# A change to a kernel

A Trainium2 kernel in Tile. Each change is traced through the code before it is run; then its result is given, and at the end why.

## The inputs

From the reference program:

~~~python
kernel_name = 'mk_conv_attn_hybrid_d2_conv_nchw384_2a8d00'
~~~

The reference program's inputs, by name, type and shape:

~~~text
x: float32 [8, 384, 32, 32]
L0_conv_qkv_w: float32 [384, 1152]
L0_conv_qkv_b: float32 [1152]
L0_conv_proj_w: float32 [384, 384]
L0_conv_proj_b: float32 [384]
L0_conv_mlp_w1: float32 [2, 192]
L0_conv_mlp_b1: float32 [192]
L0_conv_mlp_w2: float32 [192, 8]
L0_conv_mlp_b2: float32 [8]
L1_attn_qkv_w: float32 [1152, 384]
L1_attn_proj_w: float32 [384, 384]
L1_attn_proj_b: float32 [384]
L1_ffn_W1: float32 [1536, 384]
L1_ffn_b1: float32 [1536]
L1_ffn_W2: float32 [384, 1536]
L1_ffn_b2: float32 [384]
~~~

## The kernel

This version passes the check below. Parts that the changes do not touch are left out, as marked.

~~~python
from contextlib import ExitStack
import concourse.bass as bass
import concourse.tile as tile
from concourse import bass_isa, mybir
from concourse._compat import with_exitstack
from concourse.bass import ts
from concourse.masks import make_identity
F32 = mybir.dt.float32
F32R = mybir.dt.float32r
AF = mybir.ActivationFunctionType
ALU = mybir.AluOpType
AX = mybir.AxisListType
PSUM = bass.MemoryType.PSUM
DRAM = bass.MemoryType.DRAM
P = 128
QP = P // 2
B, C, IH, IW = 8, 384, 32, 32
N = IH * IW
KC = C // P
MT = N // P
HALF = 512
NH = N // HALF
H0, D0 = 8, 48
S0 = 64
NP0 = H0 // 2
# ... lines 26 to 30 left out
GW = 2 * IH - QROWS
GROUPS = 32
H1, D1 = 6, 64
NP1 = H1 // 2
# ... lines 35 to 40 left out
LAG = 2
class _Later:
    def __init__(self):
        self.due = []
    def after(self, steps, work):
        self.due.append([steps, work])
# ... lines 47 to 56 left out
def _pipeline(units, first, second):
    held = []
    for u in units:
        held.append((u, first(u)))
        if len(held) > LAG:
            second(*held.pop(0))
    for h in held:
        second(*h)
def _layer0(tc, ins, x1, flag):
    nc = tc.nc
    x = ins["x"]
    with ExitStack() as ctx:
        const = ctx.enter_context(tc.tile_pool(name="a_const", bufs=1))
        xp = ctx.enter_context(tc.tile_pool(name="a_x", bufs=1))
        qkp = ctx.enter_context(tc.tile_pool(name="a_qk", bufs=NP0))
        ep = ctx.enter_context(tc.tile_pool(name="a_e", bufs=9))
        small = ctx.enter_context(tc.tile_pool(name="a_small", bufs=2))
        dram = ctx.enter_context(tc.tile_pool(name="a_dram", bufs=2, space=DRAM))
        ps = ctx.enter_context(tc.tile_pool(name="a_ps", bufs=4, space=PSUM))
        def mm2(name):
            return ps.tile([P, NH, HALF], F32, tag="p", name=name)
        def etile(name, shape=(P, N)):
            return ep.tile(list(shape), F32, tag="e", name=name)
        def flat2(t):
            return t.rearrange("p h q -> p (h q)")
        later = _Later()
        rsqrt = const.tile([P, 1], F32, tag="rsqrt", name="rsqrt")
        over = const.tile([P, 1], F32, tag="over", name="over")
        nc.gpsimd.memset(rsqrt, -0.5)
        nc.gpsimd.memset(over, -1.0)
# ... lines 87 to 89 left out
        def backwards(last, *dims):
            dims = [(1, n) if isinstance(n, int) else n for n in dims]
            return bass.AP(last.tensor, last.offset, [last.ap[0]] + [[-s, n] for s, n in dims])
        QT, QN = 32, 2 * HALF
        rel = etile("rel")
# ... lines 95 to 106 left out
        with nc.allow_non_contiguous_dma(reason="a bias, once"):
# ... lines 108 to 113 left out
        table = dram.tile([H0, NREL], F32, tag="table", name="table", bufs=1)
        def load(b):
            t = xp.tile([P, KC, N], F32, tag="xn", name=f"xn{b}")
# ... lines 117 to 122 left out
        bqk = const.tile([P, 2, NP0], F32, tag="bqk", name="bqk")
        bv = const.tile([P, C], F32, tag="bv", name="bv")
        wp = const.tile([P, NP0, C], F32, tag="wp", name="wp")
# ... lines 126 to 130 left out
        def load_weights_qk():
# ... lines 132 to 136 left out
            with nc.allow_non_contiguous_dma(reason="a bias, once"):
                for j in range(2):
                    nc.sync.dma_start(
                        bqk[j * S0 : j * S0 + D0],
                        bass.AP(
                            qkv_b.tensor, qkv_b.offset + j * D0, [[1, D0], [C, 2], [2 * D0, NP0]]
                        ),
                    )
        def load_weights_v_out():
            nc.sync.dma_start(wv, qkv_w[:, 2 * C : 3 * C].rearrange("(k p) c -> p k c", p=P))
            nc.sync.dma_start(bv, qkv_b[2 * C : 3 * C].partition_broadcast(P))
            pw = ins["L0_conv_proj_w"]
            for j in range(2):
                nc.sync.dma_start(
                    wp[j * S0 + SP : (j + 1) * S0],
                    bass.AP(
                        pw.tensor, pw.offset + j * D0 * C, [[C, D0], [2 * D0 * C, NP0], [1, C]]
                    ),
                )
            with nc.allow_non_contiguous_dma(reason="a bias, once"):
                nc.sync.dma_start(bp, ins["L0_conv_proj_b"].rearrange("(k p) -> p k", p=P))
        oT = const.tile([P, NP0, N], F32, tag="oT", name="oT")
        sums = const.tile([P, B, NP0, 2 * N // P], F32, tag="sums", name="sums")
        grow = const.tile([P, H0, GW, IW], F32, tag="grow", name="grow")
        WR = GW // 4
        def hidden(r):
            hids = {}
            for k in range(2):
                for a in range(2):
# ... lines 166 to 172 left out
                    hid = etile(f"hid{r}{k}{a}", (HC, 2, HALF))
# ... lines 174 to 179 left out
        def table_part(r, hids):
# ... lines 181 to 187 left out
            part = etile(f"part{r}", (P, HALF))
# ... lines 189 to 196 left out
        def grow_part(h, c):
            run = (WR - 1) * RW + IW
            wide = etile(f"wide{h}_{c}", (P, WR, RW))
# ... lines 200 to 211 left out
        def group_norm(b, xn):
# ... lines 213 to 222 left out
            def gather():
                with nc.allow_non_contiguous_dma(reason="statistics"):
# ... lines 225 to 232 left out
            def scatter():
                nc.vector.bn_aggr(mv, gs)
                nc.gpsimd.tensor_scalar(mv[:, 1:2], mv[:, 1:2], 1e-5, 0.0, ALU.add, ALU.add)
                nc.gpsimd.tensor_tensor(mv[:, 1:2], mv[:, 1:2], rsqrt[:GROUPS], ALU.pow)
# ... lines 237 to 239 left out
                nc.gpsimd.tensor_copy(of, mv.unsqueeze(1).to_broadcast([GROUPS, C // GROUPS, 2]))
                with nc.allow_non_contiguous_dma(reason="statistics"):
# ... lines 242 to 246 left out
            def apply(engine=nc.gpsimd):
                for k in range(KC):
                    engine.tensor_scalar(
# ... lines 250 to 254 left out
        def project_qk(b, xn):
            qk = {}
            for pair in range(NP0):
                t = qkp.tile([P, 2, N], F32, tag="qk", name=f"qk{b}_{pair}")
                qk[pair] = t
                for s in range(2):
# ... lines 261 to 278 left out
                    later.step()
            return qk
        def project_v(b, xn):
            for m2 in range(MT // 2):
# ... lines 283 to 295 left out
                later.step()
        acc = {}
        def scores(b, qk, u, weigh):
# ... lines 299 to 311 left out
            for j in range(2):
                e = etile(f"e{b}_{pair}_{h}_{m2}_{j}")
# ... lines 314 to 318 left out
                nc.scalar.activation(e, e, AF.Exp)
                es.append(e)
            if finish is not None:
                finish()
            return es
        def weigh(b, u, es):
            pair, h, m2 = u
            if m2 == 0:
                acc[b, pair] = mm2(f"o{b}_{pair}_{h}")
            po = acc[b, pair]
            for i in range(2):
                for r in range(2):
                    keys = ts(r, QP)
                    for j in range(2):
                        nc.tensor.matmul(
                            po[ts(j, S0), r], v[keys, 2 * m2 + i, 2 * pair + j, :],
                            es[j][keys, ts(i, HALF)], start=(m2 == 0 and i == 0),
                            stop=(m2 == MT // 2 - 1 and i == 1),
                        )
            if m2 < MT // 2 - 1:
                return None
            o = oT[:, pair, ts(h, HALF)]
            nc.scalar.copy(o, po[:, 0])
            def finish():
                nc.vector.tensor_add(o, po[:, 1], o)
                if h == NH - 1:
                    divide(b, pair)
            return finish
        def divide(b, pair):
            o = oT[:, pair]
            sd = dram.tile([2, N], F32, tag="sd", name=f"sd{b}_{pair}")
            rd = dram.tile([2, N], F32, tag="rd", name=f"rd{b}_{pair}")
            mine = sums[:, b, pair]
            inv = small.tile([P, 2 * N // P], F32, tag="inv", name=f"inv{b}_{pair}")
            for j in range(2):
                nc.sync.dma_start(sd[j : j + 1], oT[j * S0 : j * S0 + 1, pair])
            with nc.allow_non_contiguous_dma(reason="sums"):
                nc.sync.dma_start(mine, sd.rearrange("j (p c) -> (j p) c", c=2 * N // P))
# ... lines 357 to 363 stand in the diff
            later.after(3, spread)
        def project_out(b, apart=False):
            res, pps = [], [None] * KC
            for m in range(KC):
                res.append(etile(f"res{b}_{m}"))
                nc.sync.dma_start(res[m], x[b, ts(m, P)].rearrange("p h w -> p (h w)"))
            def products(m, pairs):
                if pps[m] is None:
                    pps[m] = mm2(f"pp{b}_{m}")
                for k in pairs:
                    for h in range(NH):
                        nc.tensor.matmul(
                            pps[m][:, h], wp[:, k, ts(m, P)], oT[:, k, ts(h, HALF)],
                            start=(k == 0), stop=(k == NP0 - 1),
                        )
            if apart:
                for m in range(KC):
                    products(m, range(NP0 - 1))
                later.finish()
            for m in range(KC):
                products(m, range(NP0 - 1, NP0) if apart else range(NP0))
                nc.vector.scalar_tensor_tensor(
                    res[m], flat2(pps[m]), bp[:, m : m + 1], res[m], ALU.add, ALU.add
                )
                nc.sync.dma_start(x1[b][ts(m, P), :], res[m])
        units = [
            (pair, h, m2) for pair in range(NP0) for h in range(NH) for m2 in range(MT // 2)
        ]
        with tc.manual_schedule():
            stages = group_norm(0, first)
            for stage in stages[:3]:
                stage()
            hids = [hidden(r) for r in range(2)]
            load_weights_qk()
            stages[3]()
            for r in range(2):
                table_part(r, hids[r])
            stages[4](nc.vector)
            load_weights_v_out()
            parts = [(h, c) for h in range(H0) for c in range(4)]
            def grow_parts(n):
                for _ in range(n):
                    grow_part(*parts.pop(0))
            for i in range(12):
                later.after(i + 1, lambda i=i: grow_parts(3 if i < 8 else 2))
            qk = project_qk(0, first)
            project_v(0, first)
            for b in range(B):
                held = []
                for i, u in enumerate(units):
                    done = held.pop(0) if len(held) == LAG else None
                    held.append(
                        (u, scores(b, qk, u, lambda: weigh(b, *done) if done else None))
                    )
                    if i == 1 and b + 1 < B:
                        xn = load(b + 1)
                        for at, stage in zip((5, 6, 7, 10, 13), group_norm(b + 1, xn)):
                            later.after(at, stage)
                    if i == 3 and b > 0:
                        project_out(b - 1)
                    later.step()
                if b + 1 < B:
                    qk = project_qk(b + 1, xn)
                for done in held:
                    finish = weigh(b, *done)
                    if finish is not None:
                        finish()
                if b + 1 < B:
# ... lines 432 to 438 stand in the diff
        nc.vector.tensor_scalar(good, good, -1.0, 1.0, ALU.mult, ALU.add)
        bad = const.tile([P, 1], F32, tag="bad", name="bad")
        worst = const.tile([P, 1], F32, tag="worst", name="worst")
        nc.vector.tensor_reduce(bad, good, AX.X, ALU.max)
        nc.gpsimd.partition_all_reduce(worst, bad, P, bass_isa.ReduceOp.max)
        nc.vector.tensor_copy(flag, worst)
def _layer0_shifted(tc, ins, x1):
    nc = tc.nc
    x = ins["x"]
    with ExitStack() as ctx:
        const = ctx.enter_context(tc.tile_pool(name="g_const", bufs=1))
        ident = const.tile([P, P], F32, tag="ident", name="ident")
        make_identity(nc, ident)
        gn_eps = const.tile([P, 1], F32, tag="gn_eps", name="gn_eps")
        nc.vector.memset(gn_eps, 1e-5)
        gmat = const.tile([P, KC, C], F32, tag="gmat", name="gmat")
        nc.sync.dma_start(gmat, ins["gmat"].rearrange("(k p) c -> p k c", p=P))
        wqk = const.tile([P, KC, 2, H0, S0], F32, tag="wqk", name="wqk")
        wv = const.tile([P, KC, C], F32, tag="wv", name="wv")
        bqk = const.tile([P, 2, NP0], F32, tag="bqk", name="bqk")
        bv = const.tile([P, C], F32, tag="bv", name="bv")
        wp = const.tile([P, NP0, C], F32, tag="wp", name="wp")
        bp = const.tile([P, KC], F32, tag="bp", name="bp")
        nc.gpsimd.memset(wqk, 0.0)
        nc.gpsimd.memset(bqk, 0.0)
        nc.gpsimd.memset(wp, 0.0)
        qkv_w, qkv_b = ins["L0_conv_qkv_w"], ins["L0_conv_qkv_b"]
        for k in range(KC):
            for s in range(2):
                nc.sync.dma_start(
                    wqk[:, k, s, :, 0:D0],
                    qkv_w[ts(k, P), ts(s, C)].rearrange("p (h d) -> p h d", d=D0),
                )
        nc.sync.dma_start(wv, qkv_w[:, 2 * C : 3 * C].rearrange("(k p) c -> p k c", p=P))
        nc.sync.dma_start(bv, qkv_b[2 * C : 3 * C].partition_broadcast(P))
        for h in range(H0):
# ... lines 475 to 479 left out
        with nc.allow_non_contiguous_dma(reason="a bias, once"):
# ... lines 481 to 483 left out
        xp = ctx.enter_context(tc.tile_pool(name="g_x", bufs=1))
        one = ctx.enter_context(tc.tile_pool(name="g_one", bufs=1))
        two = ctx.enter_context(tc.tile_pool(name="g_two", bufs=2))
        sp = ctx.enter_context(tc.tile_pool(name="g_s", bufs=4))
        small = ctx.enter_context(tc.tile_pool(name="g_small", bufs=4))
        ps_s = ctx.enter_context(tc.tile_pool(name="g_ps_s", bufs=2, space=PSUM))
        ps_t = ctx.enter_context(tc.tile_pool(name="g_ps_t", bufs=2, space=PSUM))
        ps_m = ctx.enter_context(tc.tile_pool(name="g_ps_m", bufs=2, space=PSUM))
# ... lines 492 to 495 left out
        def load(b):
            t = xp.tile([P, KC, N], F32, tag="x", name="x")
            nc.sync.dma_start(t, x[bass.ds(b, 1)].rearrange("o (k p) h w -> p (o k) (h w)", p=P))
            return t
        def group_norm(b, xt, xn):
            stats = small.tile([P, KC, NH, 6], F32, tag="gst", name=f"gst")
            mv = small.tile([P, KC, 2], F32, tag="gmv", name=f"gmv")
            for k in range(KC):
                for h in range(NH):
                    nc.vector.bn_stats(stats[:, k, h, :], xt[:, k, ts(h, HALF)])
# ... lines 506 to 528 left out
            nc.vector.reciprocal(rstd, rstd)
            for k in range(KC):
                nc.vector.tensor_scalar(
                    xn[:, k, :], xt[:, k, :], gmean[:, k : k + 1], rstd[:, k : k + 1],
# ... lines 533 to 547 left out
        def project_qk(b, pair, xn):
            qk = two.tile([P, 2, N], F32, tag="qk", name=f"qk{pair}")
# ... lines 550 to 567 left out
        def batch(b, xt):
            xn = one.tile([P, KC, N], F32, tag="xn", name=f"xn")
            group_norm(b, xt, xn)
            project_v(b, xn)
            oT = one.tile([P, NP0, N], F32, tag="oT", name=f"oT")
            qks, pts = {}, {}
            def scores(u):
# ... lines 575 to 581 left out
                s = ps_s.tile([P, N], F32, tag="s", name="s" + name)
# ... lines 583 to 587 left out
                e = sp.tile([P, N], F32, tag="e", name="e" + name)
# ... lines 589 to 597 left out
                nc.scalar.activation(e, e, AF.Exp, bias=nmx, accum_out=den)
                rden = small.tile([P, 1], F32, tag="rden", name="rden" + name)
                nc.vector.reciprocal(rden, den)
                nc.gpsimd.tensor_scalar(e, e, rden, 1.0, ALU.mult, ALU.mult)
                return e
            def weigh(u, e):
# ... lines 604 to 627 left out
                nc.scalar.copy(oT[rows, pair, ts(q2, 2 * P)], po[rows, 0 : 2 * P])
            units = [
                (pair, q2, j, i)
                for pair in range(NP0) for q2 in range(MT // 2) for j in range(2) for i in range(2)
            ]
            _pipeline(units, scores, weigh)
            for h in range(NH):
                for m in range(KC):
                    pp = mm(f"pp{h}_{m}")
                    for k in range(NP0):
                        nc.tensor.matmul(
                            pp, wp[:, k, ts(m, P)], oT[:, k, ts(h, HALF)],
                            start=(k == 0), stop=(k == NP0 - 1),
                        )
                    xs = xt[:, m, ts(h, HALF)]
                    nc.vector.scalar_tensor_tensor(xs, pp, bp[:, m : m + 1], xs, ALU.add, ALU.add)
            nc.sync.dma_start(x1[bass.ds(b, 1)].rearrange("o (k p) n -> p (o k) n", p=P), xt)
        with tc.For_i(0, B, 1) as b:
            batch(b, load(b))
def _relative_bias(tc, ins, grow):
    nc = tc.nc
    with ExitStack() as ctx:
        once = ctx.enter_context(tc.tile_pool(name="r_once", bufs=1))
        pool = ctx.enter_context(tc.tile_pool(name="r_pool", bufs=2))
        psum = ctx.enter_context(tc.tile_pool(name="r_psum", bufs=2, space=PSUM))
        dram = ctx.enter_context(tc.tile_pool(name="r_dram", bufs=1, space=DRAM))
# ... lines 654 to 660 left out
        with nc.allow_non_contiguous_dma(reason="a bias, once"):
            nc.sync.dma_start(b1, ins["L0_conv_mlp_b1"].rearrange("(k p) -> p k", p=HC))
        nc.sync.dma_start(w2, ins["L0_conv_mlp_w2"].rearrange("(k p) h -> p k h", p=HC))
        nc.sync.dma_start(b2, ins["L0_conv_mlp_b2"].unsqueeze(1))
        table = once.tile([H0, NREL], F32, tag="table", name="table")
        for at in range(0, NREL, HALF):
            n = min(HALF, NREL - at)
            hid = pool.tile([HC, 2, HALF], F32, tag="hid", name=f"hid{at}")
            for k in range(2):
                ph = psum.tile([HC, HALF], F32, tag="ph", name=f"ph{at}_{k}")
                nc.tensor.matmul(
                    ph[:, :n], w1[:, ts(k, HC)], rel[:, at : at + n], start=True, stop=True
                )
                nc.scalar.activation(hid[:, k, :n], ph[:, :n], AF.Gelu, bias=b1[:, k : k + 1])
            pb = psum.tile([H0, HALF], F32, tag="pb", name=f"pb{at}")
            for k in range(2):
                nc.tensor.matmul(
                    pb[:, :n], w2[:, k, :], hid[:, k, :n], start=(k == 0), stop=(k == 1)
                )
            nc.vector.tensor_scalar_add(table[:, at : at + n], pb[:, :n], b2)
        flat = dram.tile([H0, NREL], F32, tag="flat", name="flat")
        nc.sync.dma_start(flat, table)
        run = (GW - 1) * RW + IW
        for h in range(H0):
            wide = pool.tile([P, GW, RW], F32, tag="wide", name=f"wide{h}")
            src = flat[h : h + 1, :]
            for dy in range(QROWS):
                nc.sync.dma_start(
                    wide[ts(dy, IW)].rearrange("p w c -> p (w c)")[:, :run],
                    bass.AP(src.tensor, src.offset + dy * RW, [[1, IW], [1, run]]),
                )
            last = wide[:, GW - 1, IW - 1 : IW]
            nc.vector.tensor_copy(
                grow[:, h], bass.AP(last.tensor, last.offset, [last.ap[0], [-RW, GW], [-1, IW]])
            )
def _layer1(tc, ins, x1, out):
    nc = tc.nc
    with ExitStack() as ctx:
        const = ctx.enter_context(tc.tile_pool(name="b_const", bufs=1))
# ... lines 700 to 706 stand in the diff
        ps = ctx.enter_context(tc.tile_pool(name="b_ps", bufs=4, space=PSUM))
        def mm2(name):
            return ps.tile([P, NH, HALF], F32, tag="p", name=name)
        def wtile(name, shape=(P, N)):
            return work.tile(list(shape), F32, tag="w", name=name)
        def flat2(t):
            return t.rearrange("p h q -> p (h q)")
        def load(b):
            t = xp.tile([P, KC, N], F32, tag="x", name=f"bx{b}")
            nc.sync.dma_start(t, x1[b].rearrange("(k p) n -> p k n", p=P))
            return t
        def chunked(name, cols):
            t = const.tile([P, ins[name].shape[0] // P, cols], F32, tag=name, name=name)
            nc.sync.dma_start(t, ins[name].rearrange("(k p) c -> p k c", p=P))
            return t
        def per_partition(name):
            n = ins[name].shape[0] // P
            t = const.tile([P, n], F32, tag=name, name=name)
            with nc.allow_non_contiguous_dma(reason="a bias, once"):
                nc.scalar.dma_start(t, ins[name].rearrange("(k p) -> p k", p=P))
            return t
        wqkv = chunked("L1_attn_qkv_wT", 3 * C)
        first = load(0)
        wp = chunked("L1_attn_proj_wT", C)
        w1 = const.tile([P, KC, FF], F32R, tag="w1", name="w1")
        w2 = const.tile([P, FC, C], F32R, tag="w2", name="w2")
        bp = per_partition("L1_attn_proj_b")
# ... lines 734 to 742 stand in the diff
        nc.vector.memset(heads, 0.0)
        for j in range(2):
            nc.vector.memset(heads[ts(j, D1), ts(j, 16)], 1.0)
        v = const.tile([P, MT, C], F32, tag="v", name="v")
        def center():
            for at, n in ((0, 2 * HALF), (2 * HALF, 3 * C - 2 * HALF)):
                pm = mm2(f"cm{at}")
                for h in range(-(-n // HALF)):
                    w = min(HALF, n - h * HALF)
                    for k in range(KC):
                        cols = slice(at + h * HALF, at + h * HALF + w)
                        nc.tensor.matmul(
                            pm[:, h, :w], ones, wqkv[:, k, cols], start=(k == 0), stop=(k == KC - 1)
                        )
                mean = wtile(f"cmean{at}")
                nc.scalar.activation(mean[:, :n], flat2(pm)[:, :n], AF.Copy, scale=1.0 / C)
                for k in range(KC):
                    w = wqkv[:, k, at : at + n]
                    nc.vector.tensor_sub(w, w, mean[:, :n])
            for k in range(KC):
                w = wqkv[:, k, 0 : 2 * C].rearrange("p (h d) -> p h d", d=D1)
                hm = small.tile([P, 2 * H1], F32, tag="hm", name=f"hm{k}")
                nc.vector.tensor_reduce(hm, w, AX.X, ALU.add)
                nc.vector.tensor_scalar_mul(hm, hm, 1.0 / D1)
                nc.vector.tensor_sub(w, w, hm.unsqueeze(2).to_broadcast([P, 2 * H1, D1]))
        def square(name, xt, k):
            sq = wtile(f"tsq{name}_{k}")
            nc.scalar.activation(sq, xt[:, k], AF.Square)
            return sq
        def token_sums(name, xt, sqs):
            pst = mm2("ts" + name)
            for k in range(KC):
                for i, s in enumerate((xt[:, k], sqs[k])):
                    for h in range(NH):
                        nc.tensor.matmul(
# ... lines 778 to 780 left out
            rows = wtile("tr" + name, (P, HALF))
            nc.scalar.copy(rows, pst[:, 0])
            d = dram.tile([4, HALF], F32, tag="ts", name="td" + name)
            nc.sync.dma_start(d, rows[0:P:32])
            c = small.tile([P, 2, MT], F32, tag="tc", name="tc" + name)
            with nc.allow_non_contiguous_dma(reason="statistics"):
                nc.sync.dma_start(
                    c, bass.AP(d.tensor, d.offset, [[MT, P], [N, 2], [1, MT]])
                )
            return c
        def token_stats(name, c):
# ... lines 792 to 797 left out
            nc.gpsimd.tensor_tensor(var, var, rsqrt.to_broadcast([P, MT]), ALU.pow)
        def project_qk(b, pair, s, xt, dst, sq, step=True):
            pq = mm2(f"pq{b}_{pair}_{s}")
            for k in range(KC):
                for h in range(NH):
                    nc.tensor.matmul(
                        pq[:, h], wqkv[:, k, s * C + pair * P : s * C + (pair + 1) * P],
                        xt[:, k, ts(h, HALF)], start=(k == 0), stop=(k == KC - 1),
                    )
            def take():
                t = qkp.tile([P, N], F32, tag="qk", name=f"qk{b}_{pair}_{s}")
# ... lines 809 to 816 left out
                q = wtile(f"qsq{b}_{pair}_{s}")
# ... lines 818 to 822 left out
            later.step()
        def head_sums(b, pair, sq, d):
# ... lines 825 to 831 left out
            rows = wtile(f"hr{b}_{pair}", (P, HALF))
            nc.scalar.copy(rows, pst[:, 0])
            nc.sync.dma_start(d[pair], rows[0:P:16])
        def normalise_qk(b, pair, qk, d, kc, steps):
            c = small.tile([P, 8 * HALF // P], F32, tag="hc", name=f"hc{b}_{pair}")
            r = dram.tile([8, HALF], F32, tag="hi", name=f"hi{b}_{pair}")
            def spread(t):
                return t.rearrange("r q -> (r q)").rearrange("(p c) -> p c", p=P)
            with nc.allow_non_contiguous_dma(reason="statistics"):
                nc.sync.dma_start(c, spread(d[pair]))
                nc.gpsimd.tensor_scalar(c, c, D1**0.5 / (D1 - 1), 0.0, ALU.mult, ALU.add)
                nc.gpsimd.tensor_tensor(c, c, rsqrt.to_broadcast(list(c.shape)), ALU.pow)
                nc.sync.dma_start(spread(r), c)
# ... lines 845 to 852 left out
            def apply():
                rq = wtile(f"rq{b}_{pair}")
                for j in range(2):
                    nc.sync.dma_start(
                        rq[ts(j, D1)].rearrange("p (h q) -> p h q", h=NH),
                        bass.AP(
                            r.tensor, r.offset + j * HALF, [[0, D1], [2 * HALF, NH], [1, HALF]]
                        ),
                    )
                later.after(
                    steps[1], lambda: nc.vector.tensor_mul(qk[pair, 0], qk[pair, 0], rq)
                )
            later.after(steps[0], apply)
        def project_v(b, xt, m2, c=None):
            pv = mm2(f"pv{b}_{m2}")
            for i in range(2):
                for k in range(KC):
                    nc.tensor.matmul(
                        pv[:, i, 0:C],
                        xt[:, k].rearrange("c (p m) -> c m p", m=MT)[:, 2 * m2 + i],
                        wqkv[:, k, 2 * C : 3 * C], start=(k == 0), stop=(k == KC - 1),
                    )
            if c is None:
# ... lines 876 to 880 left out
            later.step()
# ... lines 882 to 884 left out
        def sign_weights(name, w):
# ... lines 886 to 890 left out
            def load():
                for g in range(NG):
                    raw.append(wtile(f"raw{name}{g}", (P, chunks, size)))
# ... lines 894 to 910 left out
        def scores(b, qk, kc, u, weigh):
            pair, h, m2 = u
            s = [mm2(f"s{b}_{pair}_{h}_{m2}_{j}") for j in range(2)]
            for i in range(2):
                for c in range(2):
                    for j in range(2):
                        rows = ts(j, D1)
# ... lines 918 to 924 left out
            for j in range(2):
                e = wtile(f"e{b}_{pair}_{h}_{m2}_{j}")
                for i in range(2):
                    m = 2 * m2 + i
                    nc.scalar.activation(
                        e[:, ts(i, HALF)], s[j][:, i], AF.Exp, scale=kc[:, pair, j, m : m + 1]
                    )
                es.append(e)
            if finish is not None:
                finish[0]()
            for j, e in enumerate(es):
                if m2 == 0:
                    total[j] = e
                elif m2 == 1:
                    t = wtile(f"t{b}_{pair}_{h}_{j}")
                    nc.vector.tensor_add(t, total[j], e)
                    total[j] = t
                else:
                    nc.vector.tensor_add(total[j], total[j], e)
                if m2 == MT // 2 - 1:
                    if h == 0:
                        folded[pair, j] = wtile(f"f{b}_{pair}_{j}")
                    t = total[j]
                    nc.vector.tensor_add(
                        folded[pair, j][:, ts(h, HALF)], t[:, 0:HALF], t[:, HALF:N]
                    )
            if finish is not None:
                finish[1]()
            return es
        def weigh(b, oT, u, es):
            pair, h, m2 = u
            if m2 == 0:
                acc[pair] = mm2(f"o{b}_{pair}_{h}")
            po = acc[pair]
            for i in range(2):
                for r in range(2):
                    keys = ts(r, QP)
                    for j in range(2):
                        at = pair * P + j * D1
                        nc.tensor.matmul(
                            po[ts(j, D1), r], v[keys, 2 * m2 + i, at : at + D1],
                            es[j][keys, ts(i, HALF)], start=(m2 == 0 and i == 0),
                            stop=(m2 == MT // 2 - 1 and i == 1),
                        )
            if m2 < MT // 2 - 1:
                return None
            o = oT[:, pair, ts(h, HALF)]
            return (
                lambda: nc.scalar.copy(o, po[:, 0]),
                lambda: nc.vector.tensor_add(o, po[:, 1], o),
            )
# ... lines 976 to 982 stand in the diff
                    nc.tensor.matmul(
                        pst[ts(2 * j + h, 32), 0], ones[:, 0:32], folded[pair, j][:, ts(h, HALF)],
                        start=True, stop=True,
                    )
            rows = wtile(f"sr{b}_{pair}", (P, HALF))
            nc.scalar.copy(rows, pst[:, 0])
            sd = dram.tile([4, HALF], F32, tag="sd", name=f"sd{b}_{pair}")
            rd = dram.tile([2, N], F32, tag="rd", name=f"rd{b}_{pair}")
            inv = small.tile([P, 2 * N // P], F32, tag="inv", name=f"inv{b}_{pair}")
            def spread(t):
                return t.rearrange("a q -> (a q)").rearrange("(p c) -> p c", p=P)
# ... lines 994 to 1008 stand in the diff
                for m in range(KC):
                    if len(pps) <= m:
                        pps.append(mm2(f"pp{b}_{m}"))
                    for k in pairs:
                        for h in range(NH):
                            nc.tensor.matmul(
                                pps[m][:, h], wp[:, k, ts(m, P)], oT[:, k, ts(h, HALF)],
                                start=(k == 0), stop=(k == NP1 - 1),
                            )
                    if NP1 - 1 in pairs:
                        nc.vector.scalar_tensor_tensor(
                            xt[:, m], flat2(pps[m]), bp[:, m : m + 1], xt[:, m], ALU.add, ALU.add
                        )
                        then(m)
        def store(b, xt, k):
            nc.sync.dma_start(out[b, ts(k, P)].rearrange("p h w -> p (h w)"), xt[:, k])
        def layer_norm(b, xt, c):
            high = wide.tile([P, KC, N], F32R, tag="o", name=f"un{b}")
            parts = []
            token_stats(f"f{b}", c)
            nc.gpsimd.tensor_mul(c[:, 0], c[:, 0], c[:, 1])
            r = dram.tile([2, N], F32, tag="lr", name=f"lr{b}")
            with nc.allow_non_contiguous_dma(reason="statistics"):
                nc.sync.dma_start(bass.AP(r.tensor, r.offset, [[MT, P], [N, 2], [1, MT]]), c)
            shift, scale = wtile(f"ls{b}"), wtile(f"lc{b}")
            nc.sync.dma_start(scale, r[1].partition_broadcast(P))
            nc.sync.dma_start(shift, r[0].partition_broadcast(P))
            un = [wtile(f"un{b}_{k}") for k in range(KC)]
            def scaled(k):
                nc.vector.tensor_mul(un[k], xt[:, k], scale)
            def shifted(k):
                nc.vector.tensor_sub(un[k], un[k], shift)
                nc.scalar.copy(high[:, k], un[k])
            def low(k):
                t = work.tile([P, N], F32R, tag="w", name=f"lun{b}_{k}")
                nc.vector.tensor_sub(t, un[k], high[:, k].bitcast(F32))
                parts.append((high[:, k], t))
# ... lines 1046 to 1060 left out
        def quant_scale(top):
            nc.vector.tensor_scalar_add(top, top, QEPS)
            nc.vector.reciprocal(top, top)
            nc.vector.tensor_scalar_mul(top, top, QB)
        def evict(y, py, bias, parts, m, engine):
            if engine is nc.scalar:
# ... lines 1067 to 1072 left out
        def feed_forward_1(b, un, between):
# ... lines 1074 to 1087 left out
            for m in range(FC):
# ... lines 1089 to 1091 left out
                y = wtile(f"y1_{b}_{m}")
                evict(y, py[m], b1, parts, m, nc.scalar)
                y1.append(y)
                later.step()
# ... lines 1096 to 1099 left out
            return y1, top
        class Supply:
            def __init__(self, b, ys, r):
                self.b, self.ys, self.r = b, ys, r
                self.parts = {}
            def gelu(self, k):
                if k < FC:
                    nc.scalar.activation(self.ys[k], self.ys[k], AF.Gelu, scale=self.r)
            def split(self, k):
                if k >= FC:
                    return
                y = self.ys[k]
                high = work.tile([P, N], F32R, tag="w", name=f"hy{self.b}_{k}")
                low = work.tile([P, N], F32R, tag="w", name=f"ly{self.b}_{k}")
                nc.vector.tensor_scalar_min(high, y, QTOP)
                nc.vector.scalar_tensor_tensor(
                    low, y, QTOP, high.bitcast(F32), ALU.min, ALU.subtract
                )
                self.parts[k] = high, low
        def feed_forward_2(b, supply, between, xt):
            py = [mm2(f"y2p{b}_{m}") for m in range(KC)]
            def products(k, m):
                for i in range(2):
                    for h in range(NH):
                        nc.tensor.matmul(
                            py[m][:, h], w2[:, k, ts(m, P)], supply.parts[k][i][:, ts(h, HALF)],
                            start=(k == 0 and i == 0), stop=(k == FC - 1 and i == 1),
                        )
            for k in range(FC):
                supply.split(k + 1)
                supply.gelu(k + 2)
                if k < FC - 2:
                    for m in range(KC):
                        products(k, m)
                between(k)
                later.step()
# ... lines 1136 to 1141 stand in the diff
                evict(y2[:, m], py[m], b2, parts, m, nc.vector if m == 1 else nc.scalar)
            top = largest(f"2_{b}", parts)
            def add(k):
                if k == 0:
                    quant_scale(top)
                nc.vector.tensor_scalar(y2[:, k], y2[:, k], top, QTOP, ALU.mult, ALU.min)
                nc.vector.scalar_tensor_tensor(
                    xt[:, k], y2[:, k], -QTOP, xt[:, k], ALU.max, ALU.add
                )
                store(b, xt, k)
            for k in range(KC):
# ... lines 1153 to 1159 stand in the diff
            def head(pair, *steps):
                head_sums(b, pair, sq, d)
                normalise_qk(b, pair, qk, d, kc, steps)
            for pair in range(NP1):
                for s in range(2):
                    project_qk(b, pair, s, xt, qk, sq)
                    if (pair, s) == (0, 1):
                        token_stats(f"a{b}", tk)
                    if s == 0 and pair > 0:
                        head(pair - 1, 2, 1)
            for work in rest:
                work()
# ... lines 1172 to 1179 stand in the diff
            return small.tile([P, NP1, 2, MT], F32, tag="kc", name=f"kc{b}")
        units = [
            (pair, h, m2) for pair in range(NP1) for h in range(NH) for m2 in range(MT // 2)
        ]
        with tc.manual_schedule():
            center()
            xt = first
            for name, w, at, totals, means, signs in (
                ("L1_ffn_W1T", w1, 1, (4, 4, 4, 5, 5), 6, (7, 7, 8, 8, 9)),
                ("L1_ffn_W2T", w2, 4, (7, 7, 8, 8, 9), 10, (11, 13, 15, 17, 19)),
            ):
                stages = sign_weights(name, w)
                later.after(at, stages[0])
                later.after(means, stages[2])
                for g in range(NG):
                    later.after(totals[g], lambda g=g, stages=stages: stages[1](g))
                    later.after(signs[g], lambda g=g, stages=stages: stages[3](g))
            qk, kc = attention_inputs(0, xt)
            behind = None
            for b in range(B):
                assert B // NG == 1
                ffn, more = b < NG, b + 1 < B
                oT = None
                held = []
                for i, u in enumerate(units):
                    done = held.pop(0) if len(held) == LAG else None
                    held.append(
# ... lines 1207 to 1213 stand in the diff
                            behind()
                            behind = None
                        oT = wide.tile([P, KC, N], F32, tag="o", name=f"oT{b}")
                        ahead = load(b + 1) if more else None
# ... lines 1218 to 1238 stand in the diff
                else:
                    nqk, sq, d, nkc = {}, {}, head_rows(b + 1), kc_tile(b + 1)
                    sqs = [square(f"a{b + 1}", ahead, k) for k in range(KC)]
                    def project(pair, s, step=True):
                        return project_qk(b + 1, pair, s, ahead, nqk, sq, step)
                    def normalise(pair, *steps):
                        normalise_qk(b + 1, pair, nqk, d, nkc, steps)
# ... lines 1246 to 1255 stand in the diff
                    fc = token_sums(f"f{b}", xt, fsq)
                    un, normal = layer_norm(b, xt, fc)
                    tk = token_sums(f"a{b + 1}", ahead, sqs)
                    project(0, 1)
                    project(1, 0)
                    head_sums(b + 1, 0, sq, d)
                    take = project(1, 1, step=False)
                    normal()
                    take()
                    def between_1():
                        head_sums(b + 1, 1, sq, d)
                        normalise(0, 5, 6)
                        normalise(1, 6, 6)
                    supply = Supply(b, *feed_forward_1(b, un, between_1))
                    supply.gelu(0)
                    supply.gelu(1)
                    take = project(2, 0, step=False)
                    supply.split(0)
                    take()
                    project(2, 1)
                    def between_2(k):
                        if k == 0:
                            head_sums(b + 1, 2, sq, d)
                            normalise(2, 6, 3)
                        elif k == 4:
                            token_stats(f"a{b + 1}", tk)
                        elif k > 4 and (k - 5) % 2 == 0:
                            scale_v(tk, (k - 5) // 2)
                    feed_forward_2(b, supply, between_2, xt)
                xt, qk, kc = ahead, nqk, nkc
@with_exitstack
def tile_conv_attn_hybrid(ctx: ExitStack, tc: tile.TileContext, ins, out):
    dram = ctx.enter_context(tc.tile_pool(name="x1", bufs=1, space=DRAM))
    x1 = dram.tile([B, C, N], F32, tag="x1", name="x1")
    state = ctx.enter_context(tc.tile_pool(name="state", bufs=1))
    flag = state.tile([P, 1], mybir.dt.int32, tag="flag", name="flag")
# ... lines 1292 to 1307 left out
def kernel(**inputs):
# ... lines 1309 to 1324 left out
    out = nc.dram_tensor("out_0_dram", (B, C, IH, IW), F32, kind="ExternalOutput").ap()
# ... lines 1326 to 1329 left out
~~~

## The check

Each version is built for the chip and then run in the instruction-level simulator with its race detector on. The run must end, and the outputs must be finite and agree with the reference within bounds. A version can fail by a data race, a semaphore race, a deadlock, NaN or inf, wrong values, a read of memory that it has not written, or a refusal by the build. The simulator fills memory that was never written with NaN and refuses most reads of bytes that still belong to an earlier tile. Tile gives a tile its slot at its first write; tiles of one tag take their slots in the order in which the code first writes them, while other ready work may be reordered; a deadlock over slots is found when the kernel is built.

## Change 1, to the kernel above

~~~diff
--- before.py
+++ after.py
@@ -357,7 +357,7 @@
                 nc.gpsimd.tensor_tensor(inv, mine, over.to_broadcast([P, 2 * N // P]), ALU.pow)
                 nc.sync.dma_start(rd.rearrange("j (p c) -> (j p) c", c=2 * N // P), inv)
             def spread():
-                rb = etile(f"rb{b}_{pair}")
+                rb = const.tile([P, N], F32, tag="rb", name=f"rb{b}_{pair}")
                 for j in range(2):
                     nc.sync.dma_start(rb[ts(j, S0)], rd[j].partition_broadcast(S0))
                 later.after(2, lambda: nc.gpsimd.tensor_mul(o, o, rb))
@@ -432,7 +432,7 @@
                     project_v(b + 1, xn)
             project_out(B - 1, apart=True)
         every = sums.rearrange("p b n c -> p (b n c)")
-        good = const.tile([P, B * NP0 * 2 * N // P], F32, tag="good", name="good")
+        good = etile("good", (P, B * NP0 * 2 * N // P))
         nc.vector.tensor_scalar(good, every, 1e-20, None, ALU.is_ge)
         nc.vector.tensor_scalar(every, every, 1e30, None, ALU.is_le)
         nc.vector.tensor_mul(good, good, every)
@@ -700,7 +700,7 @@
         xp = ctx.enter_context(tc.tile_pool(name="b_x", bufs=2))
         qkp = ctx.enter_context(tc.tile_pool(name="b_qk", bufs=2 * NP1))
         wide = ctx.enter_context(tc.tile_pool(name="b_wide", bufs=1))
-        work = ctx.enter_context(tc.tile_pool(name="b_work", bufs=17))
+        work = ctx.enter_context(tc.tile_pool(name="b_work", bufs=16))
         small = ctx.enter_context(tc.tile_pool(name="b_small", bufs=2))
         dram = ctx.enter_context(tc.tile_pool(name="b_dram", bufs=2, space=DRAM))
         later = _Later()
@@ -734,9 +734,9 @@
         b1 = per_partition("L1_ffn_b1")
         b2 = per_partition("L1_ffn_b2")
         rsqrt = const.tile([P, 1], F32, tag="rsqrt", name="rsqrt")
-        over = const.tile([P, 1], F32, tag="over", name="over")
         nc.gpsimd.memset(rsqrt, -0.5)
-        nc.gpsimd.memset(over, -1.0)
+        tiny = const.tile([P, 2], F32, tag="tiny", name="tiny")
+        nc.gpsimd.memset(tiny, 0.0)
         ones = const.tile([P, P], F32, tag="ones", name="ones")
         nc.vector.memset(ones, 1.0)
         heads = const.tile([P, 32], F32, tag="heads", name="heads")
@@ -976,7 +976,7 @@
         def weigh_last(b, oT, done):
             for finish in weigh(b, oT, *done) or ():
                 finish()
-        def divide(b, oT, pair, engine=None):
+        def divide(b, oT, pair, steps=(2, 2)):
             pst = mm2(f"sum{b}_{pair}")
             for h in range(NH):
                 for j in range(2):
@@ -994,15 +994,17 @@
             with nc.allow_non_contiguous_dma(reason="sums"):
                 nc.sync.dma_start(sd, rows[0:P:32])
                 nc.sync.dma_start(inv, spread(sd))
-                if engine is None:
-                    nc.gpsimd.tensor_tensor(inv, inv, over.to_broadcast([P, 2 * N // P]), ALU.pow)
-                else:
-                    engine.reciprocal(inv, inv)
-                nc.sync.dma_start(spread(rd), inv)
-            rb = wtile(f"rb{b}_{pair}")
-            for j in range(2):
-                nc.sync.dma_start(rb[ts(j, D1)], rd[j].partition_broadcast(D1))
-            return lambda engine: engine.tensor_mul(oT[:, pair], oT[:, pair], rb)
+            def invert():
+                nc.vector.reciprocal(inv, inv)
+                with nc.allow_non_contiguous_dma(reason="sums"):
+                    nc.sync.dma_start(spread(rd), inv)
+                rb = const.tile([P, N], F32, tag="rb", name=f"rb{b}_{pair}")
+                for j in range(2):
+                    nc.sync.dma_start(rb[ts(j, D1)], rd[j].partition_broadcast(D1))
+                later.after(
+                    steps[1], lambda: nc.vector.tensor_mul(oT[:, pair], oT[:, pair], rb)
+                )
+            later.after(steps[0], invert)
         def project_out(b, oT, xt, then):
             pps = []
             for pairs in (range(NP1 - 1), range(NP1 - 1, NP1)):
@@ -1136,6 +1138,7 @@
             for m in range(KC):
                 for k in (FC - 2, FC - 1):
                     products(k, m)
+            nc.scalar.activation(tiny[:, 1:2], tiny[:, 0:1], AF.Exp)
             y2 = wide.tile([P, KC, N], F32, tag="o", name=f"y2_{b}")
             parts = small.tile([P, KC], F32, tag="parts2", name=f"parts2_{b}")
             for m in range(KC):
@@ -1153,7 +1156,7 @@
                 later.after(k + 1, lambda k=k: add(k))
         def head_rows(b):
             return dram.tile([NP1, 8, HALF], F32, tag="hs", name=f"hd{b}")
-        def attention_inputs(b, xt, rest=(), then=None):
+        def attention_inputs(b, xt, rest=()):
             d, qk, sq = head_rows(b), {}, {}
             kc = kc_tile(b)
             tk = token_sums(f"a{b}", xt, [square(f"a{b}", xt, k) for k in range(KC)])
@@ -1172,8 +1175,6 @@
                 later.step()
             for m2 in range(MT // 2):
                 project_v(b, xt, m2, tk)
-            if then is not None:
-                then()
             head(NP1 - 1, 3, 2)
             return qk, kc
         def kc_tile(b):
@@ -1207,7 +1208,7 @@
                         (u, scores(b, qk, kc, u, lambda: weigh(b, oT, *done) if done else None))
                     )
                     if done and done[0][1:] == (NH - 1, MT // 2 - 1):
-                        divide(b, oT, done[0][0])(nc.gpsimd)
+                        divide(b, oT, done[0][0])
                     later.step()
                     if i == 3:
                         if behind is not None:
@@ -1218,21 +1219,16 @@
                 if not more:
                     for done in held:
                         weigh_last(b, oT, done)
-                    multiply = divide(b, oT, NP1 - 1, nc.vector)
+                    divide(b, oT, NP1 - 1)
                     later.finish()
-                    multiply(nc.vector)
                     project_out(b, oT, xt, lambda m: store(b, xt, m))
                     break
                 if not ffn:
-                    late = []
-                    def last(i, b=b, oT=oT, held=held, late=late):
+                    def last(i, b=b, oT=oT, held=held):
                         weigh_last(b, oT, held[i])
                         if i == 1:
-                            late.append(divide(b, oT, NP1 - 1))
-                    nqk, nkc = attention_inputs(
-                        b + 1, ahead, [lambda: last(0), lambda: last(1)],
-                        lambda: late[0](nc.gpsimd),
-                    )
+                            divide(b, oT, NP1 - 1)
+                    nqk, nkc = attention_inputs(b + 1, ahead, [lambda: last(0), lambda: last(1)])
                     behind = lambda b=b, oT=oT, xt=xt: project_out(
                         b, oT, xt, lambda m: store(b, xt, m)
                     )
@@ -1246,10 +1242,9 @@
                     for i in range(2):
                         project_v(b + 1, ahead, i)
                         weigh_last(b, oT, held[i])
-                    multiply = divide(b, oT, NP1 - 1, nc.vector)
+                    divide(b, oT, NP1 - 1, (1, 1))
                     for m2 in range(2, MT // 2):
                         project_v(b + 1, ahead, m2)
-                    multiply(nc.vector)
                     fsq = []
                     project_out(b, oT, xt, lambda m: fsq.append(square(f"f{b}", xt, m)))
                     project(0, 0)
~~~

### Trace

**Step 1. The hunks.**
- 357: layer 0's `rb` moves from tag "e" (9 slots) to `a_const`, tag "rb", one slot of N·4 = 4096 B per partition.
- 432: `good` moves from `a_const` (512 floats, 2048 B) to tag "e".
- 700: `b_work` goes from 17 slots to 16.
- 734: layer 1's `over` goes; `tiny` [P, 2] comes, zeroed on gpsimd.
- 976, 994: `divide` takes `steps`; reciprocal, `rd` store, `rb` loads and multiply become delayed work; `rb` sits in `b_const`, one slot.
- 1136: an Exp from `tiny[:, 0:1]` to `tiny[:, 1:2]`.
- 1153, 1172: `then` leaves `attention_inputs`.
- 1207, 1218, 1246: callers stop multiplying themselves.

**Step 2. One "rb" slot in layer 0.** Could the next `rb` be written before the previous multiply in code order? `units` holds 4·2·4 = 32 entries, 8 per pair. Pair 0 ends at unit 7, is weighed at i = 9, and `finish` calls `divide` before that trip's `later.step()`. `later.after(3, spread)` fires at i = 11 and the multiply at about i = 13. Pair 1 divides at i = 17, pair 2 at i = 25 with its multiply near 29. Pair 3 divides after `project_qk`; four `project_v` steps follow, so the multiply lands by about i = 0 of the next batch, before `project_out(b - 1)` at i = 3 and the next divide at i = 9. No two `rb` tiles overlap in code order. The last batch is drained by `later.finish()`.

**Step 3. Does `finish` run work queued by work?** The class body at 47 to 56 is left out. The kernel that passes has `spread` queue its multiply with `later.after(2, ...)`, and the last pair's `spread` runs only inside `later.finish()` before `products(m, range(NP0 - 1, NP0))`. Were nested work dropped, the last batch would be left unscaled in that pair. So nested work is run, as far as the printed use shows.

**Step 4. Space in layer 0.** Growth is 4096 − 2048 = 2048 B. The large tiles whose shapes are visible or implied are: grow 61440 (taking QROWS = 4), oT 16384, wp 6144, sums 2048, bv 1536, xn 12288, qk 4·8192 = 32768, e 9·4096 = 36864, rb 4096, and, as layer 0 shifted shows them, wqk 12288 and wv 4608; v at 8·8·64·4 = 16384. The sum is 206848 B. The Trainium skill's SBUF page gives about 208 KiB usable, which leaves about 6,000 B. What remains is small bias and statistics tiles, most of whose declarations are left out; an MLP weight is about 1 KiB. It fits on these figures, but the complete total cannot be formed.

**Step 5. `good` in tag "e".** Its 2048 B fit a 4096 B slot. `etile` is still in scope and the `ep` pool is open: the line sits inside `with ExitStack()`. It is written in full by `tensor_scalar` before `tensor_mul` and `tensor_reduce` read it. The nine slots have been freed by then or will be once the `res` stores end; nothing earlier depends on `good`. Closed.

**Step 6. Space in layer 1.** One work slot of 4096 B goes, one `rb` of 4096 B comes; `over` and `tiny` are both tiny. The sum is essentially unchanged.

**Step 7. Sixteen work slots.** Is there a place needing 17 at once with a cycle? FC is 12 by `scale_v(tk, (k - 5) // 2)` for k = 5, 7, 9, 11. In feed-forward 1, up to 12 `y` tiles and three `lun` tiles give 15, plus up to two `rq`. At `y` 11 the eviction needs `py[11]`, whose matmuls are the last readers of `lun`, so those three slots can be free before it.

Feed-forward 2 is tighter. At `supply.split(1)`: y1 to y11 (11), high and low of 0 (2), two `rq` (2) and two `qsq` of pair 2 (2) make 17 in code order, so the second `qsq` already waits; high 1 is the 18th and low 1 the 19th. Each must take a freed slot. Earlier frees in code order do not suffice; but `products(0, m)` on TensorE read only `parts[0]` and `w2`, not `parts[1]`. They need three PSUM slots of four, and the pq evictions precede `split(1)`. So TensorE proceeds while ScalarE and VectorE are held, frees high 0 and low 0 for the second `qsq` and high 1, and low 1 gets its slot once `head_sums(b + 1, 2)` has read the two `qsq`. A delay, no cycle. From k = 1 on, `y` tiles shrink by one per trip.

The start of batch 0 has ten `raw` tiles (NG = 5 by the five-entry tuples) around steps 4 to 7, with three `qsq`, one `hr` and one `rq`: 15. The lines of `stages[1]` are left out, so this count may not be complete. The attention loop needs six `e`, two `t`, two `folded`, one `sr`, near its start after `attention_inputs` one `rq`, and fewer `raw` by then; previously `rb` was added here and now is not.

**Step 8. Multiply before `project_out`, feed-forward branch.** `divide(b, oT, NP1 - 1, (1, 1))` is followed by `project_v` for m2 = 2 and 3, each ending in `later.step()`. The first step runs `invert`, the second at the latest runs the multiply. Then `project_out` is traced, so its matmuls of `oT[:, 2]` depend on the multiplied data. Exactly enough.

**Step 9. The loop's divides.** Pair 0: `divide` at i = 9, steps at 9 and 10, `invert` at 10, multiply at 12. Pair 1: 17, 18, 20. With 24 units both finish before the loop ends, and pair 2's `rb` comes after. `oT` is bound as an argument, and was allocated at i = 3, before its first write at i = 5.

**Step 10. The branch without feed-forward.** `last(1)` calls `divide` with (2, 2). The `later.step()` inside `for work in rest` is step 1; four `project_v` give steps 2 to 5. `invert` runs at 2, the multiply at 4. `behind` runs in the next batch at i = 3, later, and the next `oT` is allocated after it. With no further batch, `later.finish()` precedes `project_out`; step 3 covers the nesting.

**Step 11. Operands.** `nc.vector.reciprocal(inv, inv)` is SBUF to SBUF; `inv` is loaded from `sd` in `divide`. Its two-slot tag sees at most one pending use. `rd` is stored before both broadcasts; D1 = 64 rows twice fill all 128 partitions of `rb`. Tile orders these accesses. `tensor_mul` reads `oT` and `rb` both from partition 0, so the two-input quadrant hazard in the Trainium skill's VectorE page does not arise.

**Step 12. `tiny` and `over`.** The memset covers both columns before any Exp; exp(0) = 1 is finite and column 1 is never read in the printed lines. The printed users of `over` in layer 1 are gone; uses in omitted lines cannot be seen. `evict` follows on ScalarE, and per the skill the compiler inserts table loads, so a switch costs time, not values.

**Step 13. Weighing.** No printed line leads to a failure. The riskiest new access is the multiply of `oT[:, 2]` in the feed-forward branch, closed by the two `project_v` calls whose `later.step()` covers (1, 1). The remaining doubts are slots in `b_work` (deadlock) and layer 0 space. The forecast is that the version passes.

Verdict before the run: it passes the check (chance of passing: 83 in 100).

### Result

The version passed the check. It also gave the right result on a Trainium2 chip.

## Why change 1 passed

A near version produced NaN or inf:

~~~text
NonfiniteError: dt.float32@tiny_10984_set:[[1, 128], [1, 1]]_acted has 128 nonfinite elements, 100%
~~~

From that version to this one:

~~~diff
--- before.py
+++ after.py
@@ -736,5 +736,5 @@
         rsqrt = const.tile([P, 1], F32, tag="rsqrt", name="rsqrt")
         nc.gpsimd.memset(rsqrt, -0.5)
-        tiny = const.tile([P, 1], F32, tag="tiny", name="tiny")
+        tiny = const.tile([P, 2], F32, tag="tiny", name="tiny")
         nc.gpsimd.memset(tiny, 0.0)
         ones = const.tile([P, P], F32, tag="ones", name="ones")
@@ -1139,5 +1139,5 @@
                 for k in (FC - 2, FC - 1):
                     products(k, m)
-            nc.scalar.activation(tiny, tiny, AF.Exp)
+            nc.scalar.activation(tiny[:, 1:2], tiny[:, 0:1], AF.Exp)
             y2 = wide.tile([P, KC, N], F32, tag="o", name=f"y2_{b}")
             parts = small.tile([P, KC], F32, tag="parts2", name=f"parts2_{b}")
~~~

The weakest place is `nc.scalar.activation(tiny[:, 1:2], tiny[:, 0:1], AF.Exp)` in `feed_forward_2`, because it repeats while `nc.gpsimd.memset(tiny, 0.0)` runs once. `B` is 8. `assert B // NG == 1` and the five-entry `totals` leave `NG` = 5, so `ffn` holds for b = 0 to 4 and the instruction runs five times. Every run reads column 0, which nothing printed writes after the memset, and puts exp(0) = 1 in column 1.

In the near version `nc.scalar.activation(tiny, tiny, AF.Exp)` fed its own result back: 0, 1, 2.718, 15.15, about 3.8e6, and then infinity in fp32 on the fifth run. Its message names exactly this tile and operation, `tiny_..._acted`, with all 128 elements nonfinite. The fifth run as the overflowing one is computed, not stated in the message. The rule comes from the code: an in-place exponential in a repeated function iterates if nothing else writes its tile between the calls. The second column breaks the chain. Apart from the near version's own next run, nothing printed reads either result, so the instruction likely only brings in the Exp table early.

The delayed divides hold as well: with `(1, 1)`, two `project_v` calls each reach `later.step()`, so the multiply is issued before `project_out`.

The trace in hindsight. Step 12 decided the case: "column 1 is never read" is why the exponential cannot grow. It did not count the five executions that made the in-place form overflow.

Steps 2, 3, 8, 9 and 10 rest on the left-out `_Later` methods, step 4 on left-out layer 0 declarations, step 7 on the unprinted `FC` and the left-out `stages[1]` and matmul lines, and step 12 on unseen uses of `over`. The pass settles the doubts about `b_work` slots, layer 0 space and leftover uses of `over` for the build. The chip run adds that the result is right there.

To carry over. When a dummy activation is added to a function that runs once per batch, check whether its output is its own next input, and iterate it over every call from the initial value.
